# A change to a kernel

A Trainium2 kernel in raw Bass. Each change is traced through the code before it is run; then its result is given, and at the end why.

## The inputs

From the reference program:

~~~python
kernel_name = 'mk_decoder_postln_d2_seqx_r8_21abf2'
~~~

The reference program's inputs, by name, type and shape:

~~~text
x: float32 [2, 512, 128]
ctx_768: float32 [2, 77, 96]
mask_1x1xSxS2_bk0: bool [1, 1, 512, 77]
L0_attn_ln_g: float32 [128]
L0_attn_ln_b: float32 [128]
L0_attn_Wq: float32 [128, 128]
L0_attn_bq: float32 [128]
L0_attn_Wk: float32 [128, 128]
L0_attn_bk: float32 [128]
L0_attn_Wv: float32 [128, 128]
L0_attn_bv: float32 [128]
L0_attn_Wo: float32 [128, 128]
L0_attn_bo: float32 [128]
L0_xattn_ln_gamma: float32 [128]
L0_xattn_ln_beta: float32 [128]
L0_xattn_Wq: float32 [128, 1024]
L0_xattn_Wkv: float32 [96, 2048]
L0_xattn_Wo: float32 [1024, 128]
L0_xattn_bo: float32 [128]
L0_ffn_shared_w1: float32 [512, 128]
L0_ffn_shared_b1: float32 [512]
L0_ffn_shared_w2: float32 [128, 512]
L0_ffn_shared_b2: float32 [128]
L0_ffn_router_w: float32 [8, 128]
L0_ffn_router_b: float32 [8]
L0_ffn_spec_w1: float32 [8, 512, 128]
L0_ffn_spec_b1: float32 [8, 512]
L0_ffn_spec_w2: float32 [8, 128, 512]
L0_ffn_spec_b2: float32 [8, 128]
L1_attn_ln_w: float32 [128]
L1_attn_ln_b: float32 [128]
L1_attn_Wq: float32 [128, 128]
L1_attn_Wk: float32 [128, 128]
L1_attn_Wv: float32 [128, 256]
L1_attn_Wb: float32 [128, 4]
L1_attn_o_norm_w: float32 [64]
L1_attn_Wo: float32 [256, 128]
L1_xattn_Wq: float32 [128, 128]
L1_xattn_bq: float32 [128]
L1_xattn_Wk: float32 [96, 128]
L1_xattn_bk: float32 [128]
L1_xattn_Wv: float32 [96, 128]
L1_xattn_bv: float32 [128]
L1_xattn_Wo: float32 [128, 128]
L1_xattn_bo: float32 [128]
L1_xattn_ln_gamma: float32 [128]
L1_xattn_ln_beta: float32 [128]
L1_ffn_gate_w: float32 [8, 128]
L1_ffn_expert_gate: float32 [8, 352, 128]
L1_ffn_expert_up: float32 [8, 352, 128]
L1_ffn_expert_down: float32 [8, 128, 352]
L1_ffn_shared_gate: float32 [352, 128]
L1_ffn_shared_up: float32 [352, 128]
L1_ffn_shared_down: float32 [128, 352]
~~~

## The kernel

This version passes the check below. Parts that the changes do not touch are left out, as marked.

~~~python
import numpy as np
import concourse.bass as bass
from concourse import mybir
from contextlib import ExitStack
FP = mybir.dt.float32
U32 = mybir.dt.uint32
I32 = mybir.dt.int32
U8 = mybir.dt.uint8
F16 = mybir.dt.float16
ALU = mybir.AluOpType
ACT = mybir.ActivationFunctionType
AX = mybir.AxisListType
P = 128
B, S, D = 2, 512, 128
HT = S // P
NT = B * HT
CTX, CD = 77, 96
XH, XD = 16, 64
XI = XH * XD
E = 8
# ... lines 21 to 25 left out
GH, GK, GV = 4, 32, 64
CH = 32
NC = S // CH
NM = HT * GH
EH = 16
EP = EH * CTX
EK = (EP + P - 1) // P
ARENA = 17600
XS, WS, HS = 2.0 ** 10, 2.0 ** 6, 2.0 ** 4
# ... lines 35 to 43 stand in the diff
    ROFF[_n] = (_o, _w)
    _o += _w
RTOT = _o
TABS = [("ident", 128), ("head8", 128), ("low_incl", 32),
        ("blk_neg", 128), ("ehead", EH), ("iota", 8), ("vmask", EK * 144)]
TOFF = {}
_o = 0
for _n, _w in TABS:
    TOFF[_n] = (_o, _w)
    _o += _w
TTOT = _o
def program(nc, a):
    ctx = ExitStack()
    with ctx:
        def sb(name, shape, dt=FP):
            return ctx.enter_context(nc.sbuf_tensor(name, shape, dt))
        def sem(name):
            return ctx.enter_context(nc.semaphore(name))
        ps = ctx.enter_context(nc.psum_tensor("ps", [P, 8, 512], FP))
        tabs = sb("tabs", [P, TTOT])
        cols = sb("cols", [P, len(COLS)])
        rows = sb("rows", [P, RTOT])
        spread = sb("spread", [CTX, EK * P])
# ... lines 67 to 81 left out
        wdo = sb("wdo", [P, 2, 128])
        we = sb("we", [P, 2, 128])
        wekv = sb("wekv", [CD, 256])
        def tab(n):
            return tabs[:, TOFF[n][0]:TOFF[n][0] + TOFF[n][1]]
        def row(n):
            return rows[:, ROFF[n][0]:ROFF[n][0] + ROFF[n][1]]
        def col(n):
            return cols[:, COLS.index(n):COLS.index(n) + 1]
# ... lines 91 to 97 left out
        rt = sb("rt", [P, 3, 64])
# ... lines 99 to 105 left out
        class Carve:
            def __init__(self):
                self.at = 0
            def __call__(self, *dims):
                n = int(np.prod(dims))
# ... lines 111 to 114 left out
                if len(dims) > 1:
                    v = v.rearrange(f"p ({names}) -> p {names}", **{f"d{i}": d for i, d in enumerate(dims) if i})
                return v
        cut = Carve()
        a_qkv = cut(3, B * S)
        a_kd, a_vd, a_vs = cut(S), cut(S), cut(S)
        a_prod, a_th, a_o = cut(B * S), cut(B * S), cut(B * S)
        cut = Carve()
        b_q = cut(8, 512)
        b_s = cut(3, XH * CTX)
        assert cut.at >= 3 * B * S + 3 * S + 3 * B * S
        b_kT = cut(8, B, 2, CTX)
        b_v = cut(B, XI)
        b_pT = cut(16, 128)
        b_o = cut(2, XI)
        b_oT = cut(8, 128)
        cut = Carve()
        d_qk = cut(2, HT, 8, GK)
        d_r = cut(2, HT, GH, GV + GK)
        d_u = cut(2, HT, GH, GV)
        d_w = cut(2, HT, GH * GK)
        d_S = cut(NC, 2, GV)
        d_P = cut(2 * NM, CH)
        pbd = cut(2 * NM, 128)
        d_o = d_r.rearrange("p b t h w -> p (b t h w)")[:, 0:2 * HT * GH * GV].rearrange(
            "p (b t h w) -> p b t h w", b=2, t=HT, h=GH)
        d_sq = d_u
        inv_a = sb("inv_a", [P, CH * CH])
        inv_x = sb("inv_x", [P, CH * CH])
        inv_t = sb("inv_t", [P, 256])
        mbd = w1f[:, 0:2 * NM * 128].rearrange("p (m j) -> p m j", j=128)
        ybd = w2f[:, 0:2 * NM * 128].rearrange("p (m j) -> p m j", j=128)
        d_T = wx[:, 0:3072].rearrange("p (b w n) -> p b w n", b=2, w=3)
        d_wT = wx[:, 3072:4096].rearrange("p (b n) -> p b n", b=2)
        e_kv = z[0:CTX, :, :].rearrange("p t d -> p (t d)")[:, 0:B * 272].rearrange(
# ... lines 150 to 158 left out
        e_vb = w2f[:, 0:B * EK * 144].rearrange("p (b k n) -> p b k n", b=B, k=EK)
        e_pT = w2f[:, B * EK * 144:B * EK * 144 + EK * 128].rearrange("p (k n) -> p k n", k=EK)
        VG = [(b, k, min(k + 3, EK)) for b in range(B) for k in range(0, EK, 3)]
# ... lines 162 to 183 left out
        def s(name):
            if name not in sems:
                sems[name] = sem(name)
            return sems[name]
# ... lines 188 to 205 left out
        def need(eng, *names):
            for n in names:
                eng.wait_ge(s("in_" + n), 16)
        A, X, F, G, EX, H = range(6)
# ... lines 210 to 244 left out
        def _(sp):
            for name, dst, src in LOADS:
                sp.dma_start(dst, src).then_inc(s("in_" + name), 16)
            for n, (src, stage, _) in enumerate(SPLITS):
# ... lines 249 to 259 left out
        def _(pool):
# ... lines 261 to 263 left out
            def split(n):
                _, stage, dst = SPLITS[n]
                pool.wait_ge(s("in_split%d" % n), 16)
                scale = wscale[:, 0:1].unsqueeze(1).to_broadcast(list(stage.shape))
# ... lines 268 to 270 left out
                nc.gpsimd.tensor_tensor(dst[:, 1], stage, dst[:, 0], ALU.subtract).then_inc(s("w_split"), 1)
            split(0)
            split(1)
            for t in range(NT):
                pool.wait_ge(s("b_max"), t + 1)
                nc.gpsimd.tensor_tensor(
                    b_s[:, t % 3, :].rearrange("p (h k) -> p h k", k=CTX),
                    b_s[:, t % 3, :].rearrange("p (h k) -> p h k", k=CTX),
                    sm[:, 16 * (t % 3):16 * (t % 3) + 16].unsqueeze(2).to_broadcast([P, 16, CTX]),
                    ALU.subtract).then_inc(s("b_sub"), 1)
                if t < 4:
                    split(t + 2)
            pool.wait_ge(s("c_acc"), 2 * NE)
            nc.gpsimd.memset(inv_x[:, :], 0.0).then_inc(s("d_zero"), 1)
            pool.wait_ge(s("d_zero"), 1)
            nc.gpsimd.memset(inv_x[:, 0:CH * CH:CH + 1], 1.0).then_inc(s("d_zero"), 1)
# ... lines 287 to 292 stand in the diff
                q = slice(CH * c, CH * c + CH)
                ins = nc.gpsimd.tensor_tensor(pbd[q, :, q], d_P[q, :, :],
                                              tab("low_incl")[q, :].unsqueeze(1).to_broadcast([CH, 2 * NM, CH]),
                                              ALU.mult)
            ins.then_inc(s("d_pbd"), 1)
            pool.wait_ge(s("e_k1"), 1)
            pool.wait_ge(s("d_ybd"), 1)
            pool.wait_ge(s("d_pbd"), 1)
            for b in range(B):
                nc.gpsimd.tensor_tensor(e_kT[:, b, :].rearrange("p (h k) -> p h k", k=CTX),
                                        e_k1[:, b, :].unsqueeze(1).to_broadcast([P, EH, CTX]),
                                        tab("ehead").unsqueeze(2).to_broadcast([P, EH, CTX]),
                                        ALU.mult).then_inc(s("e_kT"), 1)
            vm = tab("vmask").rearrange("p (k n) -> p k n", k=EK)
            for n, (b, k0, k1) in enumerate(VG):
                pool.wait_ge(s("e_spread"), n + 1)
                nc.gpsimd.tensor_tensor(e_vb[:, b, k0:k1, :], e_vb[:, b, k0:k1, :], vm[:, k0:k1, :],
                                        ALU.mult).then_inc(s("e_vb"), 1)
            for n in range(6, 12):
                split(n)
            for n in range(6 * NE):
                g, c = divmod(n, 3)
                w = F1C[c][1]
                pool.wait_ge(s("f_high"), n + 1)
                nc.gpsimd.tensor_tensor(hp[1][0:w, g % 2, 1, c, :], hid[0:w, g % 2, c, :],
                                        hp[1][0:w, g % 2, 0, c, :], ALU.subtract).then_inc(s("f_low"), 1)
        @block.scalar
        def _(act):
            def turn(use, half, g=None, b=None):
                act.wait_ge(s("turned"), nth(use, half))
                kw = dict(scale=col(g), bias=col(b)) if g else {}
                nc.scalar.activation(xT[:, tok(half)], ps[:, turn_bank(use, half), :], ACT.Identity, **kw).then_inc(
                    s("xT_ready"), 1)
            need(act, "cols")
            for half in range(2):
                turn(A, half, "a_g", "a_b")
            for half in range(2):
                for j, bias in enumerate(("a_bq", "a_bk", "a_bv")):
                    act.wait_ge(s("a_qkv_ps"), 3 * half + j + 1)
                    nc.scalar.activation(a_qkv[:, j, tok(half)], ps[:, 3 * half + j, :], ACT.Identity,
                                         bias=col(bias)).then_inc(s("a_qkv"), 1)
# ... lines 334 to 338 left out
            for g in range(7):
                act.wait_ge(s("b_kv_ps"), g + 1)
                if g < 3:
                    w = min(3, 8 - 3 * g)
                    for k in range(2):
                        q = slice(XD * k, XD * k + XD)
# ... lines 345 to 354 left out
            for i in range(NI):
# ... lines 356 to 362 left out
                if 2 <= i < NT + 2:
                    for r in range(4):
                        n = RAT[("pT", i - 2, r)]
                        act.wait_ge(s("b_ring"), n + 1)
                        nc.scalar.activation(
                            b_pT[0:CTX, 4 * r:4 * r + 4, :],
                            ps[0:CTX, ring(n), :].rearrange("p (j n) -> p j n", j=4),
                            ACT.Copy).then_inc(s("b_ringed"), 1)
                if 3 <= i:
                    for r in range(2):
                        n = RAT[("oT", i - 3, r)]
                        act.wait_ge(s("b_ring"), n + 1)
                        nc.scalar.activation(b_oT[:, 4 * r:4 * r + 4, :],
                                             ps[:, ring(n), :].rearrange("p (j n) -> p j n", j=4),
                                             ACT.Copy).then_inc(s("b_ringed"), 1)
# ... lines 378 to 381 left out
            def split_x(which, half):
# ... lines 383 to 387 left out
                nc.scalar.activation(xs[which][:, half, 0, :], xT[:, tok(half)], ACT.Copy, scale=XS).then_inc(
# ... lines 389 to 394 left out
            for half in range(2):
                for e in range(NE):
# ... lines 397 to 417 left out
                    if g == 2 * NE - 3:
                        turn(G, 0, "d_g", "d_b")
                    if e == 1:
                        act.wait_ge(s("c_combT_ps"), half + 1)
                        nc.scalar.activation(combT[:, half, :], ps[0:E, 6 + half, :], ACT.Copy,
                                             scale=WS * HS).then_inc(s("c_combT"), 1)
            for half in range(2):
                if half == 1:
                    turn(G, 1, "d_g", "d_b")
# ... lines 427 to 434 left out
            for half in range(2):
                for w in range(3):
                    act.wait_ge(s("d_turn_ps"), 3 * half + w + 1)
                    nc.scalar.activation(d_T[:, half, w, :], ps[:, 4 * half + w, :], ACT.Copy).then_inc(
                        s("d_turn"), 1)
            act.wait_ge(s("d_ab"), 1)
            nc.scalar.activation(d_P.rearrange("p (b t) i -> p b t i", b=8),
                                 ps[:, :, 0:256].rearrange("p b (t w i) -> p b t w i", t=HT, w=2)[:, :, :, 1, :],
                                 ACT.Copy).then_inc(s("d_pt"), 1)
            act.wait_ge(s("e_kT_ps"), 1)
            nc.scalar.activation(e_k1, ps[:, 0, 0:B * CTX].rearrange("p (b k) -> p b k", b=B),
                                 ACT.Copy).then_inc(s("e_k1"), 1)
            for half in range(2):
                act.wait_ge(s("d_uw_ps"), half + 1)
                uw = ps[:, 4 * half:4 * half + 4, 0:384].rearrange("p t (h w) -> p t h w", h=GH)
                for t in range(HT):
                    nc.scalar.activation(d_u[:, half, t, :, :], uw[:, t, :, 0:GV], ACT.Copy)
                    ins = nc.scalar.activation(d_w[:, half, t, :].rearrange("p (h k) -> p h k", h=GH),
                                               uw[:, t, :, GV:96], ACT.Copy)
                ins.then_inc(s("d_uw"), 1)
# ... lines 455 to 464 stand in the diff
                    act.wait_ge(s("d_oT_ps"), 2 * half + w + 1)
                    nc.scalar.activation(d_T[:, half, w, :], ps[:, 4 * half + w, :], ACT.Copy).then_inc(
                        s("d_oT"), 1)
            act.wait_ge(s("e_kT"), 2)
            for half in range(2):
                turn(EX, half)
                act.wait_ge(s("e_q_ps"), half + 1)
                nc.scalar.activation(e_q[:, half, :], ps[:, 2 * half, :], ACT.Identity,
                                     bias=col("e_bq")).then_inc(s("e_q"), 1)
            for i in range(NT + 2):
# ... lines 475 to 480 left out
                if 1 <= i <= NT:
                    for r in range(3):
# ... lines 483 to 485 left out
                        if r < 2:
                            ins = nc.scalar.activation(e_pT[:, 4 * r:4 * r + 4, :],
                                                       ps[:, 4 + n % 2, :].rearrange("p (k n) -> p k n", k=4),
                                                       ACT.Copy)
                        else:
                            nc.scalar.activation(e_pT[:, 8, :], ps[:, 4 + n % 2, 0:128], ACT.Copy)
                            ins = nc.scalar.activation(e_pT[0:EP - 9 * 128, 9, :],
                                                       ps[0:EP - 9 * 128, 4 + n % 2, 128:256], ACT.Copy)
                        ins.then_inc(s("e_pT"), 1)
                if 2 <= i:
                    t = i - 2
                    act.wait_ge(s("e_oT_ps"), t + 1)
                    nc.scalar.activation(e_oT[:, t % 2, :], ps[:, 6 + t % 2, 256:384], ACT.Copy).then_inc(
# ... lines 499 to 501 left out
            def f_high(n):
                g, c = divmod(n, 3)
# ... lines 504 to 507 left out
                nc.scalar.activation(hp[1][0:w, g % 2, 0, c, :], hid[0:w, g % 2, c, :], ACT.Copy).then_inc(
# ... lines 509 to 524 left out
        def _(dve):
            done = [0]
            def link(ins):
                done[0] += 1
                ins.then_inc(s("dve_chain"), 1)
                dve.wait_ge(s("dve_chain"), done[0])
            def bc(ap, shape):
                return ap.to_broadcast(shape)
            def inv_sqrt(v, y, w):
                link(nc.vector.tensor_scalar(w.bitcast(U32), v.bitcast(U32), 1, None,
                                             ALU.logical_shift_right))
                link(nc.vector.tensor_scalar(y.bitcast(I32), w.bitcast(I32), -1.0, MAGIC, ALU.mult, ALU.add))
                for _ in range(3):
                    link(nc.vector.tensor_tensor(w, y, y, ALU.mult))
                    link(nc.vector.scalar_tensor_tensor(w, w, -0.5, v, ALU.mult, ALU.mult))
                    link(nc.vector.scalar_tensor_tensor(y, w, 1.5, y, ALU.add, ALU.mult))
# ... lines 541 to 557 left out
            def shift(which, half, extra):
# ... lines 559 to 567 left out
                nc.vector.tensor_tensor(Ex, L, m.unsqueeze(2).to_broadcast([P, HT, E]),
                                        ALU.subtract).then_inc(s("r_shift"), 1)
            def route(which, half, eps):
# ... lines 571 to 590 left out
                iota = tab("iota").unsqueeze(1).to_broadcast([P, HT, E])
# ... lines 592 to 598 left out
                nc.vector.tensor_tensor(comb[:, til(half), :], hit[0], hit[1], ALU.add).then_inc(
# ... lines 600 to 618 left out
            for half in range(2):
# ... lines 620 to 622 left out
                nc.vector.scalar_tensor_tensor(a_o[:, tok(half)], a_vs, 0.5, a_th[:, tok(half)],
                                               ALU.mult, ALU.add).then_inc(s("a_o"), 1)
# ... lines 625 to 636 left out
            def low_x(which, half):
                dve.wait_ge(s("x_high"), 2 * which + half + 1)
                nc.vector.scalar_tensor_tensor(xs[which][:, half, 1, :], xT[:, tok(half)], XS,
                                               xs[which][:, half, 0, :], ALU.mult, ALU.subtract).then_inc(
# ... lines 641 to 647 left out
            for i in range(NI):
# ... lines 649 to 668 left out
                if 2 <= i < NT + 2:
                    t = i - 2
                    dve.wait_ge(s("b_pv"), t + 1)
                    nc.vector.tensor_tensor(
                        b_o[:, t % 2, :].rearrange("p (h d) -> p h d", d=XD),
                        ps[:, 6:8, :].rearrange("p b (h d) -> p (b h) d", d=XD),
                        rs[t % 3].unsqueeze(2).to_broadcast([P, XH, XD]), ALU.mult).then_inc(s("b_o"), 1)
                if 3 <= i:
# ... lines 677 to 679 left out
                    nc.vector.tensor_tensor(pre[:, t, :], ps[:, ring(n), 0:128], pre[:, t, :],
                                            ALU.add).then_inc(s("b_yadd"), 1)
# ... lines 682 to 700 left out
            def c_low(g):
                for c in range(C0):
                    dve.wait_ge(s("c_high"), C0 * g + c + 1)
                    nc.vector.scalar_tensor_tensor(hp[0][:, g % 2, 1, c, :], hid[:, g % 2, c, :], HS,
                                                   hp[0][:, g % 2, 0, c, :], ALU.mult,
                                                   ALU.subtract).then_inc(s("c_low"), 1)
# ... lines 707 to 737 left out
            for half in range(2):
# ... lines 739 to 745 left out
                vv, ww, yy = rt[:, 0, 0:32], rt[:, 1, 0:32], rt[:, 2, 0:32]
# ... lines 747 to 762 left out
                nc.vector.tensor_tensor(d_r[:, half, :, :, GV:96], d_qk[:, half, :, 4:8, :],
                                        b3.unsqueeze(3).to_broadcast([P, HT, GH, GK]), ALU.mult).then_inc(
# ... lines 765 to 768 left out
            nc.vector.tensor_tensor(e_kv[:, :, 0:256], ps[0:CTX, 3, :].rearrange("p (b n) -> p b n", b=B),
                                    rows[0:CTX, o:o + 256].unsqueeze(1).to_broadcast([CTX, B, 256]),
                                    ALU.add).then_inc(s("e_kv"), 1)
            dve.wait_ge(s("e_kv"), 1)
            link(nc.vector.tensor_tensor(e_sq, e_kv[:, :, 0:128], e_kv[:, :, 0:128], ALU.mult))
            vv, ww, yy = rt[0:CTX, 0, 0:B], rt[0:CTX, 1, 0:B], rt[0:CTX, 2, 0:B]
# ... lines 775 to 777 left out
            nc.vector.tensor_tensor(e_kv[:, :, 0:128], e_kv[:, :, 0:128],
                                    yy.unsqueeze(2).to_broadcast([CTX, B, 128]), ALU.mult).then_inc(s("e_kn"), 1)
# ... lines 780 to 791 left out
            for sz in (2, 4, 8, 16):
                g, step = CH // (2 * sz), 2 * sz * (CH + 1)
                parts = {16: 4, 8: 2}.get(sz, 1)
                w = sz // parts
                for second in range(2):
                    todo, off = [], 0
                    for p0 in range(0, sz, w):
                        if second:
                            ni, nk, nj = w, sz, p0 + w
                            left = inv_x, sz * (CH + 1) + CH * p0, CH, 0, 1, step
                            right = inv_t, 0, 0, 1, sz, sz * sz
                            out = at(inv_x, sz * CH + CH * p0, (step, g), (CH, ni), (1, nk))
                        else:
                            ni, nk, nj = sz, w, sz - p0
                            left = inv_a, sz * CH + p0, CH, 0, 1, step
                            right = inv_x, (CH + 1) * p0, 0, 1, CH, step
# ... lines 808 to 814 left out
                        for n in range(min(g, ni)):
                            ins = nc.vector.tensor_tensor(piece(prod, n), piece(left, n), piece(right, n),
# ... lines 817 to 820 left out
                    for out, prod in todo:
                        ins = nc.vector.tensor_reduce(out, prod, AX.X, ALU.add, negate=bool(second))
                    link(ins)
            dve.wait_ge(s("d_zero"), 3)
            for c in range(4):
                q = slice(CH * c, CH * c + CH)
                ins = nc.vector.transpose(ybd[q, :, q].rearrange("p m i -> p i m"), inv_x[q, :])
            ins.then_inc(s("d_ybd"), 1)
            for half in range(2):
                dve.wait_ge(s("d_mt"), half + 1)
                nc.vector.tensor_tensor(mbd[:, NM * half:NM * half + NM, :],
# ... lines 832 to 863 stand in the diff
                norm(pre, res, half).then_inc(s("z_ready"), 1)
            for half in range(2):
                dve.wait_ge(s("e_qt_ps"), half + 1)
                nc.vector.tensor_tensor(z[:, til(half), :],
                                        ps[:, 2 * half + 1, :].rearrange("p (t d) -> p t d", t=HT),
                                        rowb("e_bq", HT), ALU.add).then_inc(s("e_qt"), 1)
            dve.wait_ge(s("e_qt"), 2)
            for half in range(2):
                qp = z[:, til(half), :]
                link(nc.vector.tensor_tensor(pre[:, til(half), :], qp, qp, ALU.mult))
                vv, ww, yy = rt[:, 0, 0:HT], rt[:, 1, 0:HT], rt[:, 2, 0:HT]
                link(nc.vector.tensor_reduce(vv, pre[:, til(half), :], AX.X, ALU.add))
                link(nc.vector.tensor_scalar(vv, vv, 1e-24, None, ALU.max))
                inv_sqrt(vv, yy, ww)
                nc.vector.tensor_scalar(sm[:, 256 + HT * half:260 + HT * half], yy, 8.0 ** -0.5, None,
                                        ALU.mult).then_inc(s("e_scale"), 1)
                link(nc.vector.tensor_tensor(pre[:, til(half), :], qp, rowb("e_bo", HT), ALU.add))
            def e_tail(half, step):
# ... lines 882 to 884 left out
                elif step == 1:
                    link(nc.vector.tensor_tensor(z[:, hs, :], z[:, hs, :], rowb("e_g", HT), ALU.mult))
                    link(nc.vector.tensor_tensor(z[:, hs, :], z[:, hs, :], rowb("e_b", HT), ALU.add))
                    link(nc.vector.tensor_tensor(pre[:, hs, :], z[:, hs, :], res[:, hs, :], ALU.add))
# ... lines 889 to 892 left out
            for i in range(NT + 2):
                if 1 <= i <= NT:
                    t = i - 1
                    dve.wait_ge(s("e_pv"), t + 1)
                    den = rt[:, t % 2, 16:32]
                    link(nc.vector.reciprocal(den, ps[:, 6 + t % 2, 128:144]))
                    nc.vector.tensor_tensor(e_o[:, t % 2, :].rearrange("p (h d) -> p h d", h=EH),
                                            ps[:, 6 + t % 2, 0:128].rearrange("p (h d) -> p h d", h=EH),
                                            den.unsqueeze(2).to_broadcast([P, EH, 8]),
                                            ALU.mult).then_inc(s("e_o"), 1)
                if 2 <= i:
                    t = i - 2
                    dve.wait_ge(s("e_y"), t + 1)
                    nc.vector.tensor_tensor(pre[:, t, :], ps[:, 6 + t % 2, 384:512], pre[:, t, :],
                                            ALU.add).then_inc(s("e_yadd"), 1)
# ... lines 908 to 940 left out
        def _(pe):
            mm = nc.tensor.matmul
# ... lines 943 to 952 left out
            for half in range(2):
                pe.wait_ge(s("xT_ready"), nth(A, half))
                for j in range(3):
                    mm(ps[:, 3 * half + j, :], wa[:, j, :], xT[:, tok(half)], start=True, stop=True).then_inc(
                        s("a_qkv_ps"), 1)
            for half in range(2):
                pe.wait_ge(s("a_prod"), half + 1)
                mm(ps[:, 3 * half, :], tab("head8"), a_prod[:, tok(half)], start=True, stop=True).then_inc(
# ... lines 961 to 985 left out
            def b_queries(half):
                if half == 0:
                    pe.wait_ge(s("xT_ready"), nth(X, 0))
# ... lines 989 to 1013 left out
            def b_values(t):
# ... lines 1015 to 1017 left out
                else:
                    pe.wait_ge(s("xT_ready"), nth(X, 1))
# ... lines 1020 to 1150 left out
            for half in range(2):
                pe.wait_ge(s("d_turn"), 3 * half + 3)
                if half == 0:
                    pe.wait_ge(s("e_kv"), 1)
                for h in range(GH):
                    q = slice(GK * h, GK * h + GK)
                    for t in range(HT):
                        for c in range(4):
                            n = 128 * t + CH * c
                            ins = mm(ps[CH * c:CH * c + CH, 4 * half + h, 64 * t:64 * t + 64],
                                     d_T[q, half, 0, n:n + CH], d_T[q, half, 1:3, n:n + CH],
                                     start=True, stop=True, tile_position=(GK * h, CH * c))
# ... lines 1163 to 1166 left out
            for b in range(B):
                ins = nc.tensor.transpose(ps[:, 0, CTX * b:CTX * b + CTX], e_kv[:, b, 0:128], ident[0:CTX, 0:CTX])
# ... lines 1169 to 1171 left out
            for half in range(2):
                for t in range(HT):
                    for h in range(GH):
                        ins = mm(ps[:, 4 * half + t, 96 * h:96 * h + 96], ybd[:, NM * half + HT * h + t, :],
                                 d_r[:, half, t, h, :], start=True, stop=True)
                ins.then_inc(s("d_uw_ps"), 1)
            for half in range(2):
                pe.wait_ge(s("d_uw"), half + 1)
                for c in range(4):
                    q = slice(CH * c, CH * c + CH)
                    for t in range(HT):
                        ins = mm(ps[:, 4 * half + c, 128 * t:128 * t + 128], d_w[q, half, t, :],
                                 d_qk[q, half, t, 4:8, :], start=True, stop=True, tile_position=(CH * c, 0))
                ins.then_inc(s("d_mt"), 1)
            for half in range(2):
                pe.wait_ge(s("d_mbd"), half + 1)
                for t in range(HT):
                    ins = nc.tensor.transpose(ps[:, 4 * half, 128 * t:128 * t + 128], d_w[:, half, t, :], ident)
                ins.then_inc(s("d_wT_ps"), 1)
# ... lines 1191 to 1252 stand in the diff
                            ps[:, 4 * half + w, 128 * t:128 * t + 128],
                            d_o[:, half, t, 2 * w:2 * w + 2, :].rearrange("p h d -> p (h d)"), ident)
                    ins.then_inc(s("d_oT_ps"), 1)
                pe.wait_ge(s("d_oT"), 2 * half + 2)
                for t in range(HT):
                    for w in range(2):
                        ins = mm(ps[:, 4 * half + 2, 128 * t:128 * t + 128],
                                 d_T[:, half, w, 128 * t:128 * t + 128], wdo[:, w, :],
                                 start=(w == 0), stop=(w == 1))
                ins.then_inc(s("d_y"), 1)
            need(pe, "we")
            for half in range(2):
                turn(EX, half, res)
                pe.wait_ge(s("xT_ready"), nth(EX, half))
                mm(ps[:, 2 * half, :], we[:, 0, :], xT[:, tok(half)], start=True, stop=True).then_inc(
                    s("e_q_ps"), 1)
                for t in range(HT):
                    ins = mm(ps[:, 2 * half + 1, 128 * t:128 * t + 128],
# ... lines 1271 to 1276 left out
            pe.wait_ge(s("e_vb"), len(VG))
            for i in range(NT + 2):
                if i < NT:
                    if i >= 1:
                        pe.wait_ge(s("e_exp"), i)
                    half, t = divmod(i, HT)
                    for k in range(4):
                        ins = mm(ps[:, k, 0:4 * CTX], e_q[:, half, 128 * t:128 * t + 128],
# ... lines 1285 to 1321 left out
            def f_hidden(g):
# ... lines 1323 to 1325 left out
                for c, (f, w) in enumerate(F1C):
                    n = 3 * g + c
                    for up, free, full in ((0, "f_silu", "f_gate_ps"), (1, "f_h", "f_up_ps")):
                        if n >= 2:
                            pe.wait_ge(s(free), n - 1)
                        for i, (p, q) in enumerate(PASSES):
                            ins = mm(ps[0:w, 2 * (n % 2) + up, :], f_gu[:, p, e, F1 * up + f:F1 * up + f + w],
                                     xs[1][:, half, q, :], start=(i == 0), stop=(i == 2))
                        ins.then_inc(s(full), 1)
            def f_out(g):
                half, e = divmod(g, NE)
# ... lines 1337 to 1339 left out
                for t in range(HT):
                    for c, (f, w) in enumerate(F1C):
                        for i, (p, q) in enumerate(PASSES):
                            ins = mm(ps[:, 4 + g % 2, 128 * t:128 * t + 128],
# ... lines 1344 to 1355 left out
                    logits(1, 1)
def tables():
    p = np.arange(P)
    k = np.arange(CH)
    j = p % CH
    t = {}
    t["ident"] = np.eye(P)
    t["head8"] = p[:, None] // 8 == p[None, :] // 8
    t["low_incl"] = j[:, None] <= k[None, :]
    t["blk_neg"] = -1.0 * (p[:, None] // CH == p[None, :] // CH)
    t["ehead"] = p[:, None] // 8 == np.arange(EH)[None, :]
    t["iota"] = np.broadcast_to(np.arange(E), (P, E))
    r = np.arange(EK * P)
    h = np.concatenate([np.arange(P) // 8, np.arange(EH)])
    vm = (r[:, None] // CTX == h[None, :]) & (r[:, None] < EP)
    t["vmask"] = vm.reshape(EK, P, 144).transpose(1, 0, 2).reshape(P, EK * 144)
    tabs = np.concatenate([np.asarray(t[n], np.float32) for n, _ in TABS], 1)
    spread = (np.arange(CTX)[:, None] == r[None, :] % CTX) & (r[None, :] < EP)
    return tabs, spread.astype(np.float32)
def kernel(**inputs):
    import concourse.bacc as bacc
    from concourse.bass_utils import run_bass_kernel_spmd as run
    i = {k: np.asarray(v) for k, v in inputs.items()}
    tabs, spread = tables()
    cat = np.concatenate
    a = {
        "x": i["x"].reshape(B * S, D),
# ... lines 1383 to 1392 stand in the diff
        "wxq": i["L0_xattn_Wq"],
        "wxkv": i["L0_xattn_Wkv"],
        "wxo": i["L0_xattn_Wo"].reshape(8, P, D).transpose(1, 0, 2),
        "router": np.stack([i["L0_ffn_router_w"].T, i["L1_ffn_gate_w"].T], 1),
        "w1": cat([i["L0_ffn_shared_w1"][None], i["L0_ffn_spec_w1"]]).transpose(2, 0, 1),
        "w2": cat([i["L0_ffn_shared_w2"][None], i["L0_ffn_spec_w2"]]).reshape(NE, D, C0, P).transpose(3, 0, 2, 1)
        .reshape(P, NE, F0),
        "fb1": cat([i["L0_ffn_shared_b1"][None], i["L0_ffn_spec_b1"]]).reshape(NE, C0, P).transpose(2, 0, 1),
        "fb2": i["L0_ffn_spec_b2"],
        "wd": cat([i["L1_attn_W" + w] for w in "qkvb"], 1),
        "wdo": i["L1_attn_Wo"].reshape(2, P, D).transpose(1, 0, 2),
        "we": np.stack([i["L1_xattn_Wq"], i["L1_xattn_Wo"]], 1),
        "wekv": cat([i["L1_xattn_Wk"], i["L1_xattn_Wv"]], 1),
        "f_gu": np.stack([cat([i["L1_ffn_shared_gate"][None], i["L1_ffn_expert_gate"]]),
                          cat([i["L1_ffn_shared_up"][None], i["L1_ffn_expert_up"]])], 1).transpose(3, 0, 1, 2).reshape(P, NE, 2 * F1),
    }
    dn = cat([i["L1_ffn_shared_down"][None], i["L1_ffn_expert_down"]]).transpose(2, 0, 1)
    pad = np.zeros((3 * P - F1, NE, D), dn.dtype)
    a["f_dn"] = cat([dn, pad]).reshape(3, P, NE, D).transpose(1, 2, 0, 3).reshape(P, NE, 3 * D)
    nc = bacc.Bacc("TRN2", target_bir_lowering=False, num_devices=1)
    arrays, args = {}, {}
    for name, v in a.items():
        v = np.ascontiguousarray(v)
# ... lines 1416 to 1421 left out
~~~

## The check

Each version is built for the chip and then run in the instruction-level simulator with its race detector on. The run must end, and the outputs must be finite and agree with the reference within bounds. A version can fail by a data race, a semaphore race, a deadlock, NaN or inf, wrong values, a read of memory that it has not written, or a refusal by the build. The simulator fills memory that was never written with NaN and refuses most reads of bytes that still belong to an earlier tile. The race detector takes semaphore waits and drains, with what follows from them, as order. Queue order serves between TensorE's matmuls and transposes, except in the row-tile case below; on another engine it does not order a compute instruction's write after an earlier compute instruction's read, whatever the distance. It also counts as data races, when nothing orders them, two engines on one PSUM bank and 32-partition quadrant, reads included; two matmuls from different row tiles of one tiling mode into one bank and quadrant; and two Pool instructions in which different Q7 cores both read or both write the same 16 partitions, the cores being counted from each operand's start partition. A wait on an engine's compute instruction covers its earlier compute instructions. Most reads of SBUF or PSUM bytes last written under another tensor's name are refused, padding included.

## Change 1, to the kernel above

~~~diff
--- before.py
+++ after.py
@@ -35,9 +35,9 @@
 PASSES = ((0, 0), (0, 1), (1, 0))
 WG = 3
 MAGIC = float(0x5F3759DF)
-COLS = ["a_g", "a_b", "a_bq", "a_bk", "a_bv", "x_g", "x_b", "d_g", "d_b", "e_bq"]
+COLS = ["a_g", "a_b", "a_bq", "a_bk", "a_bv", "x_g", "x_b", "d_g", "d_b", "e_bq", "d_on"]
 ROWS = [("a_bo", 128), ("x_bo", 128), ("f_b2", 128), ("e_bq", 128), ("e_bk", 128), ("e_bv", 128),
-        ("e_bo", 128), ("e_g", 128), ("e_b", 128), ("d_on", 64), ("f_rb", 8)]
+        ("e_bo", 128), ("e_g", 128), ("e_b", 128), ("f_rb", 8)]
 ROFF = {}
 _o = 0
 for _n, _w in ROWS:
@@ -287,6 +287,10 @@
             nc.gpsimd.memset(w2f[:, 0:2 * NM * 128], 0.0)
             nc.gpsimd.memset(pbd, 0.0)
             nc.gpsimd.memset(d_S[:, 0, :, :], 0.0).then_inc(s("d_zero"), 1)
+            need(pool, "wdo", "cols")
+            nc.gpsimd.tensor_tensor(wdo[:, :, :], wdo[:, :, :],
+                                    col("d_on").unsqueeze(1).to_broadcast([P, 2, 128]), ALU.mult).then_inc(
+                s("d_wdo"), 1)
             pool.wait_ge(s("d_zero"), 3)
             pool.wait_ge(s("d_pt"), 1)
             for c in range(4):
@@ -455,10 +459,16 @@
             for half in range(2):
                 act.wait_ge(s("d_wT_ps"), half + 1)
                 nc.scalar.activation(d_wT[:, half, :], ps[:, 4 * half, :], ACT.Copy).then_inc(s("d_wT"), 1)
+            for t in range(HT):
+                act.wait_ge(s("d_o_ps"), t + 1)
+                o = ps[:, 6 + t % 2, :].rearrange("p (b n) -> p b n", b=2)
+                nc.scalar.activation(d_o[:, :, t, :, :].rearrange("p b h w -> p b (h w)"), o, ACT.Copy)
+                nc.scalar.activation(d_sq[:, :, t, :, :].rearrange("p b h w -> p b (h w)"), o,
+                                     ACT.Square).then_inc(s("d_sq"), 1)
             for n, (b, k0, k1) in enumerate(VG):
                 act.wait_ge(s("e_vb_ps"), n + 1)
                 nc.scalar.activation(e_vb[:, b, k0:k1, :],
-                                     ps[:, 6 + n % 2, 0:144 * (k1 - k0)].rearrange("p (k n) -> p k n", n=144),
+                                     ps[:, 4 + n % 2, 0:144 * (k1 - k0)].rearrange("p (k n) -> p k n", n=144),
                                      ACT.Copy).then_inc(s("e_spread"), 1)
             for half in range(2):
                 for w in range(2):
@@ -832,32 +842,32 @@
                                         ps[:, 4 * half:4 * half + 4, :].rearrange("p c (t j) -> p (c t) j", j=128),
                                         tab("blk_neg").unsqueeze(1).to_broadcast([P, NM, 128]),
                                         ALU.mult).then_inc(s("d_mbd"), 1)
-            for n in range(NC - 1):
-                dve.wait_ge(s("d_step"), n + 1)
-                nc.vector.tensor_tensor(d_S[:, n + 1, :, :], ps[:, 2 * (n % 3):2 * (n % 3) + 2, 0:GV], d_S[:, n, :, :],
-                                        ALU.add).then_inc(s("d_state"), 1)
-                dve.wait_ge(s("d_state"), n + 1)
-            for half in range(2):
-                dve.wait_ge(s("d_ws"), half + 1)
-                nc.vector.tensor_tensor(d_u[:, half, :, :, :], d_u[:, half, :, :, :],
-                                        ps[:, 4 * half:4 * half + 4, 0:256].rearrange("p h (t w) -> p t h w", t=HT),
-                                        ALU.subtract).then_inc(s("d_u"), 1)
-            for half in range(2):
-                dve.wait_ge(s("d_o_ps"), half + 1)
-                o = d_o[:, half, :, :, :]
-                link(nc.vector.tensor_copy(
-                    o, ps[:, 4 * half:4 * half + 4, 0:256].rearrange("p h (t w) -> p t h w", t=HT)))
-                link(nc.vector.tensor_tensor(d_sq[:, half, :, :, :], o, o, ALU.mult))
-                vv, ww, yy = rt[:, 0, 0:16], rt[:, 1, 0:16], rt[:, 2, 0:16]
-                link(nc.vector.tensor_reduce(vv.rearrange("p (t h) -> p t h", t=HT),
-                                             d_sq[:, half, :, :, :], AX.X, ALU.add))
-                link(nc.vector.tensor_scalar(vv, vv, 1.0 / GV, 1e-5, ALU.mult, ALU.add))
-                inv_sqrt(vv, yy, ww)
-                link(nc.vector.tensor_tensor(
-                    o, o, yy.rearrange("p (t h) -> p t h", t=HT).unsqueeze(3).to_broadcast([P, HT, GH, GV]),
-                    ALU.mult))
+            vv, ww, yy = rt[:, 0, 0:32], rt[:, 1, 0:32], rt[:, 2, 0:32]
+            def d_square_sums(t):
+                dve.wait_ge(s("d_sq"), t + 1)
+                return nc.vector.tensor_reduce(vv.rearrange("p (b t h) -> p b t h", b=2, t=HT)[:, :, t, :],
+                                               d_sq[:, :, t, :, :], AX.X, ALU.add)
+            for n in range(NC):
+                if n < NC - 1:
+                    dve.wait_ge(s("d_step"), n + 1)
+                    nc.vector.tensor_tensor(d_S[:, n + 1, :, :], ps[:, 2 * (n % 2):2 * (n % 2) + 2, 0:GV],
+                                            d_S[:, n, :, :], ALU.add).then_inc(s("d_state"), 1)
+                    dve.wait_ge(s("d_state"), n + 1)
+                t, c = divmod(n, 4)
+                if c == 3:
+                    dve.wait_ge(s("d_ws"), t + 1)
+                    u = d_u[:, :, t, :, :].rearrange("p b h w -> p b (h w)")
+                    nc.vector.tensor_tensor(u, u, ps[:, 4 + t % 2, :].rearrange("p (b n) -> p b n", b=2),
+                                            ALU.subtract).then_inc(s("d_u"), 1)
+                if c == 2 and t >= 1:
+                    d_square_sums(t - 1)
+            link(d_square_sums(HT - 1))
+            link(nc.vector.tensor_scalar(vv, vv, 1.0 / GV, 1e-5, ALU.mult, ALU.add))
+            inv_sqrt(vv, yy, ww)
+            for half in range(2):
+                o = d_o[:, half, :, :, :].rearrange("p t h w -> p (t h) w")
                 nc.vector.tensor_tensor(
-                    o, o, row("d_on").unsqueeze(1).unsqueeze(1).to_broadcast([P, HT, GH, GV]),
+                    o, o, yy[:, NM * half:NM * half + NM].unsqueeze(2).to_broadcast([P, NM, GV]),
                     ALU.mult).then_inc(s("d_on"), 1)
             for half in range(2):
                 join(half, 4 * half + 2, "d_y", half + 1)
@@ -1191,62 +1201,69 @@
             def d_new(n):
                 t, c = divmod(n, 4)
                 q = slice(CH * c, CH * c + CH)
-                if n >= 3:
-                    pe.wait_ge(s("d_state"), n - 2)
+                if n >= 2:
+                    pe.wait_ge(s("d_state"), n - 1)
                 for b in range(2):
                     for h in range(GH):
-                        mm(ps[GK * h:GK * h + GK, 2 * (n % 3) + b, 0:GV], d_qk[q, b, t, 4 + h, :],
+                        mm(ps[GK * h:GK * h + GK, 2 * (n % 2) + b, 0:GV], d_qk[q, b, t, 4 + h, :],
                            d_u[q, b, t, h, :], start=True, stop=False, tile_position=(CH * c, GK * h),
                            skip_group_check=True)
+            def d_against_state(n, left, bank, first):
+                t, c = divmod(n, 4)
+                for b in range(2):
+                    for h in range(GH):
+                        q = slice(GK * h, GK * h + GK)
+                        ins = mm(ps[CH * c:CH * c + CH, bank, GV * (GH * b + h):GV * (GH * b + h) + GV],
+                                 left[q, b, CH * n:CH * n + CH], d_S[q, n, b, :],
+                                 start=first or (b == 0 and h == 0), stop=first,
+                                 tile_position=(GK * h, CH * c), skip_group_check=True)
+                return ins
+            def d_within(t):
+                if t == 0:
+                    pe.wait_ge(s("d_pbd"), 1)
+                pe.wait_ge(s("d_u"), t + 1)
+                for b in range(2):
+                    for h in range(GH):
+                        k = GV * (GH * b + h)
+                        ins = mm(ps[:, 6 + t % 2, k:k + GV], pbd[:, NM * b + HT * h + t, :], d_u[:, b, t, h, :],
+                                 start=False, stop=True, skip_group_check=True)
+                ins.then_inc(s("d_o_ps"), 1)
             pe.wait_ge(s("d_wT"), 2)
             d_new(0)
-            for n in range(NC - 1):
+            for n in range(NC):
+                t, c = divmod(n, 4)
+                if n >= 1:
+                    pe.wait_ge(s("d_state"), n)
+                if n < NC - 1:
+                    for b in range(2):
+                        ins = mm(ps[:, 2 * (n % 2) + b, 0:GV], mbd[:, NM * b + HT * c + t, :], d_S[:, n, b, :],
+                                 start=False, stop=True, skip_group_check=True)
+                    ins.then_inc(s("d_step"), 1)
+                if c == 1 and t >= 1:
+                    d_within(t - 1)
+                if c == 0 and t >= 2:
+                    pe.wait_ge(s("d_u"), t - 1)
+                ins = d_against_state(n, d_wT, 4 + t % 2, True)
+                if c == 3:
+                    ins.then_inc(s("d_ws"), 1)
+                if c == 0 and t >= 2:
+                    pe.wait_ge(s("d_sq"), t - 1)
+                d_against_state(n, d_T[:, :, 2, :], 6 + t % 2, False)
                 if n + 1 < NC - 1:
                     d_new(n + 1)
-                if n >= 1:
-                    pe.wait_ge(s("d_state"), n)
-                t, c = divmod(n, 4)
-                for b in range(2):
-                    ins = mm(ps[:, 2 * (n % 3) + b, 0:GV], mbd[:, NM * b + HT * c + t, :], d_S[:, n, b, :],
-                             start=False, stop=True, skip_group_check=True)
-                ins.then_inc(s("d_step"), 1)
-                if n < len(VG):
-                    e_b, k0, k1 = VG[n]
-                    if n >= 2:
-                        pe.wait_ge(s("e_spread"), n - 1)
-                    for k in range(k0, k1):
-                        ins = mm(ps[:, 6 + n % 2, 144 * (k - k0):144 * (k - k0) + 144],
-                                 spread[:, 128 * k:128 * k + 128], e_kv[:, e_b, 128:272], start=True, stop=True)
-                    ins.then_inc(s("e_vb_ps"), 1)
-            pe.wait_ge(s("d_state"), NC - 1)
-            pe.wait_ge(s("e_spread"), len(VG))
-            for half in range(2):
-                for h in range(GH):
-                    q = slice(GK * h, GK * h + GK)
-                    for t in range(HT):
-                        for c in range(4):
-                            n = 128 * t + CH * c
-                            ins = mm(ps[CH * c:CH * c + CH, 4 * half + h, GV * t:GV * t + GV],
-                                     d_wT[q, half, n:n + CH], d_S[q, 4 * t + c, half, :],
-                                     start=True, stop=True, tile_position=(GK * h, CH * c))
-                ins.then_inc(s("d_ws"), 1)
-            pe.wait_ge(s("d_pbd"), 1)
-            for half in range(2):
-                pe.wait_ge(s("d_u"), half + 1)
-                for h in range(GH):
-                    q = slice(GK * h, GK * h + GK)
-                    for t in range(HT):
-                        mm(ps[:, 4 * half + h, GV * t:GV * t + GV], pbd[:, NM * half + HT * h + t, :],
-                           d_u[:, half, t, h, :], start=True, stop=False, skip_group_check=True)
-                        for c in range(4):
-                            n = 128 * t + CH * c
-                            ins = mm(ps[CH * c:CH * c + CH, 4 * half + h, GV * t:GV * t + GV],
-                                     d_T[q, half, 2, n:n + CH], d_S[q, 4 * t + c, half, :],
-                                     start=False, stop=True, tile_position=(GK * h, CH * c),
-                                     skip_group_check=True)
-                ins.then_inc(s("d_o_ps"), 1)
+            d_within(HT - 1)
+            for n, (b, k0, k1) in enumerate(VG):
+                if n >= 2:
+                    pe.wait_ge(s("e_spread"), n - 1)
+                for k in range(k0, k1):
+                    ins = mm(ps[:, 4 + n % 2, 144 * (k - k0):144 * (k - k0) + 144],
+                             spread[:, 128 * k:128 * k + 128], e_kv[:, b, 128:272], start=True, stop=True)
+                ins.then_inc(s("e_vb_ps"), 1)
+            pe.wait_ge(s("d_wdo"), 1)
             for half in range(2):
                 pe.wait_ge(s("d_on"), half + 1)
+                if half == 1:
+                    pe.wait_ge(s("e_spread"), len(VG))
                 for w in range(2):
                     for t in range(HT):
                         ins = nc.tensor.transpose(
@@ -1383,10 +1400,11 @@
         "tabs": tabs, "spread": spread,
         "cols": np.stack([i[n] for n in ("L0_attn_ln_g", "L0_attn_ln_b", "L0_attn_bq", "L0_attn_bk",
                                          "L0_attn_bv", "L0_xattn_ln_gamma", "L0_xattn_ln_beta",
-                                         "L1_attn_ln_w", "L1_attn_ln_b", "L1_xattn_bq")], 1),
+                                         "L1_attn_ln_w", "L1_attn_ln_b", "L1_xattn_bq")]
+                         + [cat([i["L1_attn_o_norm_w"]] * (P // GV))], 1),
         "rows": cat([i["L0_attn_bo"], i["L0_xattn_bo"], i["L0_ffn_shared_b2"], i["L1_xattn_bq"],
                      i["L1_xattn_bk"], i["L1_xattn_bv"], i["L1_xattn_bo"], i["L1_xattn_ln_gamma"],
-                     i["L1_xattn_ln_beta"], i["L1_attn_o_norm_w"], i["L0_ffn_router_b"]]),
+                     i["L1_xattn_ln_beta"], i["L0_ffn_router_b"]]),
         "ctxT": i["ctx_768"].reshape(B * CTX, CD).T,
         "mask": i["mask_1x1xSxS2_bk0"].reshape(S, CTX),
         "wa": np.stack([i["L0_attn_W" + w] for w in "qkvo"], 1),
~~~

### Trace

1. Hunks in order.
- COLS/ROWS and `kernel`: `d_on` moves from a 64-wide row to a 128-partition column, `o_norm_w` repeated `P // GV` = 2 times.
- Pool: new in-place `wdo *= col("d_on")`, new semaphore `d_wdo`, waits on `in_wdo` and `in_cols`.
- ACT: new loop over t copies bank `6 + t % 2` into `d_o` and squares it into `d_sq`, incrementing `d_sq`. The `e_vb` source moves to bank `4 + n % 2`.
- DVE: the state banks become `2 * (n % 2)`. The `d_u` subtraction is now per t from bank `4 + t % 2`. Square sums are per t into `rt[:, 0, 0:32]`, followed by one `inv_sqrt`.
- PE: `d_new` uses banks 0 to 3. New `d_against_state` and `d_within` sit inside the state loop. The VG matmuls move after the loop, onto banks 4 and 5.

2. Constants. HT = 4, NC = 16, NM = 16, GH = 4, GK = 32, GV = 64, CH = 32. EP = 1232, EK = 10, so VG has 2 × 4 = 8 entries. In `d_against_state` the column offset `GV * (GH * b + h)` runs over 0, 64, ..., 448, so the eight outputs fill the 512 columns of one bank exactly.

3. `d_against_state`, first trip. For n = 0, t = 0, c = 0, the call is `d_against_state(0, d_wT, 4, True)`. The output is `ps[CH * c:CH * c + CH, bank, ...]`, the operands start at `q = slice(GK * h, GK * h + GK)`, and `tile_position=(GK * h, CH * c)`.
- b=0, h=0: tile (0, 0), partitions 0–31, bank 4, columns 0–63.
- b=0, h=1: tile (32, 0), partitions 0–31, bank 4, columns 64–127.
- b=0, h=2: tile (64, 0), same bank and quadrant, columns 128–191.
- b=0, h=3: tile (96, 0), columns 192–255.
- b=1 repeats the four row tiles at columns 256–511.

All are 32×32 tiles (K = 32 partitions of `left[q, ...]`, M = 32 columns `CH * n:CH * n + CH`), so they share one tiling mode.

4. Does anything order these matmuls? The inner loops contain no `wait_ge` and no drain, and only the last instruction is returned. The removed code wrote `ps[..., 4 * half + h, ...]`, one bank per h, so each row tile had its own bank. The new code takes h out of the bank index and puts it into the column offset. The Trainium skill, page "PSUM — Partial Sum Buffer", states that different row tiles may not access one bank at the same time, that software must synchronise them, and that two such writes into one bank and quadrant raise a collision. Disjoint columns do not help. The check excludes row tiles from TensorE queue order. `skip_group_check=True` by its name concerns accumulation groups and adds no ordering. The matmuls for h=0 and h=1 are therefore an unordered pair on bank 4, quadrant 0.

5. Other trips. At n = 6 (t=1, c=2) the four row tiles write bank 5, partitions 64–95, and then bank 7. At n = 15 (t=3, c=3) they write banks 5 and 7, partitions 96–127. All 32 calls contain the pattern, independent of timing.

6. Is n = 0 reached? PE waits on `d_wT` ≥ 2, which ACT's unchanged loop gives before its new `d_o_ps` loop. `d_new(0)` and the `mbd` matmuls need nothing new. On Pool, `need(pool, "wdo", "cols")` needs `in_wdo` at 16. The `LOADS` list is left out. `wdo` is read by the passing PE code, and the waits PE holds for it are not printed. If the wait is met, `d_pbd` follows as before. In any case `d_pbd` is first needed at n = 5, after the pair of step 4.

7. Earlier users of bank 4. ACT reads `ps[:, 4 * half, :]` for `d_wT`, closed by `pe.wait_ge(s("d_wT"), 2)`. DVE's `mbd` read of banks 4–7 is closed by `pe.wait_ge(s("d_mbd"), half + 1)`. The earlier `d_mt` matmuls used row tile `CH * c` on bank `4 * half + c` in another tile shape (M = 128) and are covered through those waits.

8. `d_new` on two slots. Trip n uses row tile `CH * c`, and h selects the column tile, so one call uses a single row tile. `d_new(2)` reuses banks 0 and 1 after `d_state` ≥ 1. That count follows DVE's read at n = 0, which followed `d_step` 1, so both the DVE read and the earlier row tile are ordered. At n = 14 the wait is 13, which frees banks 0 and 1 from trip 12.

9. Accumulation flags. With `first` True every matmul has `start=True, stop=True`, so nothing accumulates. With `first` False only b=0, h=0 starts, clearing the bits of that bank and quadrant. The seven others overwrite disjoint columns. `d_within` then adds with `start=False` over all four quadrants, each of which was set by c = 0..3. This is the first idiom of the same PSUM page, and the values would hold if the writes were serialised.

10. Cross-engine banks and counts.
- Bank 4 reuse at n = 8 waits `d_u` ≥ 1, which follows DVE's read at n = 3.
- Bank 6 reuse at n = 8 waits `d_sq` ≥ 1, which follows ACT's reads for t = 0.
- `d_within(0)` at n = 5 waits `d_u` ≥ 1. DVE gives it after `d_ws` 1, sent by PE at n = 3.
- DVE `d_square_sums(0)` at n = 6 waits `d_sq` ≥ 1, which comes from `d_o_ps` 1 at PE n = 5.
- `d_state` reaches 15 and PE's highest wait is 15. `d_ws`, `d_u`, `d_o_ps` and `d_sq` each reach 4.
- VG trips 0 and 1 write banks 4 and 5 after `d_within(3)` waited `d_u` ≥ 4.

No cycle appears among these waits.

11. SBUF aliases. `d_sq = d_u`: ACT overwrites slice t after `d_o_ps` t+1, which covers `d_within(t)` and the earlier `d_new` reads of that t. `d_o` aliases `d_r`, last read by the `d_uw_ps` matmuls that ACT already waited for. DVE's final scaling of `d_o` follows `d_sq` ≥ 4, which covers the earlier copies. `vv` is ordered (b t h), matching `yy[:, NM * half:...]` against `p (t h) w`. The first write of `vv` at n = 6 follows `d_state` self-waits, which cover earlier DVE reads of `rt`.

12. The weight fold. After the transposes, partition p of `d_T[:, half, w]` is (h, d) with d = p % 64. Scaling the rows of `wdo` by the doubled `o_norm_w` is therefore equal to the removed multiply. PE reads `wdo` after `d_wdo` ≥ 1. All Pool operands are in SBUF and start at partition 0. For half 1, bank 4 and 5 transposes wait `e_spread` ≥ 8. Half 0 uses banks 0–2, freed by `d_state` 15.

13. Weighing. The semaphores balance, and the aliases and the arithmetic close on printed lines. The one fault that stands is step 4: four row tiles of one tiling mode write the same bank and quadrant back to back with no wait. It is certain on every schedule and is met at n = 0, on bank 4, partitions 0–31. The forecast is a data race reported as a PSUM bank conflict in `d_against_state`.

Verdict before the run: it fails with a data race (chance of passing: 3 in 100).

### Result

The version failed with a data race.

~~~text
RaceCondition: Serialization hazard (Pool instruction with Q7 core 2 reading SBUF partitions 32-47 then Pool instruction with Q7 core 0 reading SBUF partitions 32-47): the earlier instruction is Pool instruction #39 and engine Pool is only synchronized with Pool instructions through #38 when the current instruction issues; two Q7 cores both reading, or both writing, the same 16 SBUF partitions at the same time can corrupt data and hang the Pool engine (seen on trn2 hardware). Make the Pool engine wait for the earlier instruction's completion before it issues the current one.
Earlier instruction:
I-155 :  PL TensorTensor wait:S[in_cols]>=16 out=[dt.float32@wdo_set:[[256, 128], [1, 256]]] in=[dt.float32@wdo_set:[[256, 128], [1, 256]], dt.float32@cols_set+10:[[11, 128], [0, 2], [0, 128]]] op=AluOpType.mult  update:S[d_wdo]++1
Current instruction:
I-159 :  PL TensorTensor out=[dt.float32@arena_set+574496:[[17600, 32], [128, 32], [1, 32]]] in=[dt.float32@arena_set+573440:[[17600, 32], [1, 1024]], dt.float32@tabs_set+60416:[[1880, 32], [0, 32], [1, 32]]] op=AluOpType.mult 
~~~

## Trying a fix

The earlier instruction is the fold into `wdo`, on 128 partitions; Q7 core 2 reads partitions 32-47. The current one is the `pbd` multiply at c = 1: its operands start at partition 32, so core 0 reads 32-47. Pool is synchronized only through #38, and the fold is #39. Change 1 put the fold before `pool.wait_ge(s("d_zero"), 3)`, and neither that wait nor `d_pt` covers it. Step 12's start at partition 0 misses the `pbd` slices. Pool must wait for `d_wdo` before the loop, which covers c = 1, 2, 3. Step 4's row tiles come later than this stop and still break the check's rule. `d_against_state` must therefore finish one h before the next; waits keep the banks and columns that the readers use.

~~~diff
--- before.py
+++ after.py
@@ -293,4 +293,5 @@
                 s("d_wdo"), 1)
             pool.wait_ge(s("d_zero"), 3)
+            pool.wait_ge(s("d_wdo"), 1)
             pool.wait_ge(s("d_pt"), 1)
             for c in range(4):
@@ -1211,11 +1212,14 @@
             def d_against_state(n, left, bank, first):
                 t, c = divmod(n, 4)
-                for b in range(2):
-                    for h in range(GH):
-                        q = slice(GK * h, GK * h + GK)
+                for h in range(GH):
+                    q = slice(GK * h, GK * h + GK)
+                    for b in range(2):
                         ins = mm(ps[CH * c:CH * c + CH, bank, GV * (GH * b + h):GV * (GH * b + h) + GV],
                                  left[q, b, CH * n:CH * n + CH], d_S[q, n, b, :],
                                  start=first or (b == 0 and h == 0), stop=first,
                                  tile_position=(GK * h, CH * c), skip_group_check=True)
+                    if h < GH - 1:
+                        ins.then_inc(s("d_row"), 1)
+                        pe.wait_ge(s("d_row"), 3 * (2 * n + (0 if first else 1)) + h + 1)
                 return ins
             def d_within(t):
~~~

`d_wdo` reaches 1 without help from the `pbd` loop, so its wait orders the fold and adds no cycle. In `d_against_state` each row tile now waits for the one before. The calls run at 2n and 2n + 1, three increments each, so `d_row` climbs to 96 in step. The last matmul stays free for `d_ws`, and b = 0, h = 0 still starts the bank. The risks are a left-out use of the name `d_row` and a later fault not yet reached. Chance of passing: 82 in 100.

The patched version passed the check.

The run confirms that the patched version passes; it was not run on a chip. Neither hunk was tested alone, so no run shows the need for the `d_row` waits; they rest on the check's stated rule for row tiles. The patch cures the Pool fault. It gives up the overlap of the fold with the `pbd` loop's first trip; the overlap of row tiles in one bank and quadrant that `d_row` removes is one that the check's rule forbids. The fold could instead follow `pool.wait_ge(s("d_pbd"), 1)`, which already closes that loop; that placement was not run.

## Why change 1 failed

The rule comes from the check and the message: cores are counted from each operand's start partition, and two different cores may not both read, or both write, the same 16 partitions unordered. Trip c = 0 of the `pbd` loop starts at partition 0, uses the same cores as the fold and is clean.

Before the change, `d_zero` ≥ 3 covered every Pool instruction ahead of the loop, because its last increment sat on the last of them.

The message says that such a pair can corrupt data and hang the Pool engine, as seen on trn2 hardware.

The trace in hindsight. The forecast of a data race was right, but by a wrong cause: step 4 decided it on row tiles, while the reported race is on Pool. Step 13 is false: "The one fault that stands is step 4"; the Pool pair also stood and was met first. Step 12 holds for the new instruction but looks no further: "start at partition 0" is not true of the `pbd` loop behind it, which starts at 0, 32, 64 and 96. Step 6 rested on the left-out `LOADS`; the run shows that its waits were met, since Pool went past them. Its sentence "If the wait is met, `d_pbd` follows as before" is false: the fold is now an uncovered Pool instruction ahead of that loop, and the run stopped at c = 1, before `d_pbd` was given. The row-tile fault is not confirmed: no run showed it, and the patched version orders those row tiles along with the Pool pair. The counts in steps 2, 5, 8 and 10 hold.

To carry over. When a Pool instruction is inserted after the increment that a later Pool self-wait counts on, compare its start partition with those of the Pool instructions that follow. A 128-partition instruction and a later one starting at partition 32, where both read or both write the same partitions, need a wait or an explicit drain between them even with no shared tensor. The wait may be on the earlier instruction's completion or on that of a Pool compute instruction issued after it, since such a wait covers the earlier compute instructions.
